# A change to a kernel

A Trainium2 kernel in raw Bass. Each change is traced through the code before it is run; then its result is given, and at the end why.

## The inputs

From the reference program:

~~~python
kernel_name = 'mk_adaln_d2_jaxref_r4_f7faf7'
~~~

The reference program's inputs, by name, type and shape:

~~~text
L0_attn_x: float32 [8, 512, 256]
L0_attn_Wqkv: float32 [768, 256]
L0_attn_Wproj: float32 [256, 256]
L0_attn_bproj: float32 [256]
L0_ffn_centroids: float32 [8, 256]
L0_ffn_ln_g: float32 [8, 256]
L0_ffn_ln_b: float32 [8, 256]
L0_ffn_w1: float32 [8, 1024, 256]
L0_ffn_b1: float32 [8, 1024]
L0_ffn_w2: float32 [8, 256, 1024]
L0_ffn_b2: float32 [8, 256]
L0_c: float32 [8, 256]
L0_wmod: float32 [256, 1536]
L1_attn_Wq: float32 [256, 256]
L1_attn_Wk: float32 [256, 256]
L1_attn_Wv: float32 [256, 256]
L1_attn_Wfc: float32 [256, 256]
L1_ffn_Wg: float32 [256, 8]
L1_ffn_W1: float32 [8, 256, 512]
L1_ffn_W2: float32 [8, 512, 256]
L1_c: float32 [8, 256]
L1_wmod: float32 [256, 1536]
~~~

## The kernel

This version passes the check below. Parts that the changes do not touch are left out, as marked.

~~~python
from contextlib import ExitStack
import numpy as np
import concourse.bass as bass
from concourse import mybir
ALU = mybir.AluOpType
ACT = mybir.ActivationFunctionType
AX = mybir.AxisListType
F32 = mybir.dt.float32
I32 = mybir.dt.int32
U32 = mybir.dt.uint32
P = 128
B, S, D = 8, 512, 256
T = B * S
NT = T // P
TB = S // P
C = D // P
H, HD = 16, 16
E = 8
F0, F1 = 1024, 512
NTILE = NT + E - 1
CAP = T // E
LN_EPS = 1e-5
ATT_EPS = 1e-6
PROB_BITS = 30
SA, CA, GA, SB_, CB, GB = range(6)
def constants():
    p = np.arange(P)
    ident = np.eye(P)
    before = (p[:, None] < p[None, :])
    ones = np.ones((P, P))
    blocks = (p[:, None] // HD == p[None, :] // HD)
    iota_e = np.tile(np.arange(E) - E, (P, 1))
# ... lines 33 to 38 stand in the diff
    with ctx:
        def sbuf(name, cols, dt=F32):
            return ctx.enter_context(nc.sbuf_tensor(name, [P, cols], dt))
        def sem(name):
            return ctx.enter_context(nc.semaphore(name))
        x = sbuf("x", NT * D)
        rows = sbuf("rows", NT * D)
        wlo = sbuf("wlo", 16384)
        whi = sbuf("whi", 16384)
        cst = sbuf("cst", N_CONST)
        vs = sbuf("vs", TB * C * (P + 1))
        key = sbuf("key", NT * E)
        slot_i = sbuf("slot_i", NT, I32)
        weight = sbuf("weight", NT)
        modT = sbuf("modT", 2 * 12 * B)
        tile_expert = sbuf("tile_expert", NTILE + 1, I32)
        st = sbuf("st", TB * 6)
        mv = sbuf("mv", TB * 2)
        rstd = sbuf("rstd", TB)
# ... lines 58 to 64 stand in the diff
        modT4 = modT[:, :].rearrange("p (l j b) -> p l j b", l=2, b=B)
        vs4 = vs[:, :].rearrange("p (k c n) -> p k c n", k=TB, c=C)
        ident, before, ones, blocks = (cst[:, i * P:(i + 1) * P] for i in range(4))
        iota_e = cst[:, 4 * P:4 * P + E]
        restart = cst[:, 4 * P + E:4 * P + E + E * NT]
        tile_no = cst[:, N_CONST - NTILE - 1:N_CONST]
        mean_of = mv[:, :].rearrange("p (k s) -> p k s", s=2)[:, :, 0]
        var_of = mv[:, :].rearrange("p (k s) -> p k s", s=2)[:, :, 1]
        class Carve:
            def __init__(self, region):
                self.region, self.at = region, 0
            def __call__(self, cols, dt=F32):
                ap = self.region[:, self.at:self.at + cols]
                self.at += cols
                assert self.at <= self.region.shape[1], self.at
                return ap if dt is F32 else ap.bitcast(dt)
        mod_d = nc.dram_tensor("mod_rows", [B, 2 * 6 * D], F32).ap()
        slots_in = nc.dram_tensor("slots_in", [NTILE * P, D], F32).ap()
        slots_out = nc.dram_tensor("slots_out", [NTILE * P, D], F32).ap()
        s_x, s_cst, s_w1, s_w2, s_wa, s_modbc = (sem(n) for n in ("s_x", "s_cst", "s_w1", "s_w2", "s_wa", "s_modbc"))
        s_zero, s_scat, s_l1w, s_bias = (sem(n) for n in ("s_zero", "s_scat", "s_l1w", "s_bias"))
        class Chain:
            def __init__(self, eng, name):
                self.eng, self.sem, self.base, self.n, self.off = eng, sem(name), 0, 0, 0
            def put(self, ins):
                ins.then_inc(self.sem, 1)
                self.n += 1
                return ins
            def sync(self):
                self.eng.wait_ge(self.sem, self.off + (self.base + self.n))
            def do(self, ins):
                self.put(ins)
                self.sync()
            def loop(self, i, per):
                self.base, self.n, self.off, self.per = self.base + self.n, 0, i * per, per
            def end(self, times):
                assert self.n == self.per, f"marks in the body: {self.n}, not {self.per}"
                self.base, self.n, self.off = self.base + self.n * times, 0, 0
        def settle(eng):
            eng.nop(nofuse=True)
        def bc_mid(ap, n):
            return ap.unsqueeze(1).broadcast_to([ap.shape[0], n, ap.shape[1]])
        def bc_last(ap, n):
            return ap.unsqueeze(2).broadcast_to([ap.shape[0], ap.shape[1], n])
        cv = Carve(whi)
# ... lines 110 to 117 left out
        s_c, s_e, s_sc, s_mm, s_mr, s_md, s_z = (sem(n) for n in ("s_c", "s_e", "s_sc", "s_mm", "s_mr", "s_md", "s_z"))
        with nc.Block() as block:
            @block.sync
            def _(eng):
# ... lines 122 to 124 left out
                eng.dma_start(x3, a["x"].rearrange("(t p) d -> p t d", p=P)).then_inc(s_x, 16)
                eng.wait_ge(s_z, 1)
                eng.dma_start(slots_in.rearrange("(j p) d -> p j d", p=P), bc_mid(zeros, NTILE)).then_inc(s_zero, 16)
                eng.dma_start(wlo[:, :], a["w1"]).then_inc(s_w1, 16)
                eng.wait_ge(s_mr, 1)
                eng.dma_start(mod_d, mr[0:B, :]).then_inc(s_md, 16)
# ... lines 131 to 133 left out
            def _(eng):
                eng.wait_ge(s_c, 32)
                eng.activation(sgm, cT, ACT.Exp, scale=-1.0).then_inc(s_e, 1)
            @block.vector
            def _(eng):
# ... lines 139 to 145 left out
                eng.tensor_tensor(cT, cT, sgm, ALU.mult).then_inc(s_sc, 1)
# ... lines 147 to 162 left out
                eng.memset(small[:, 0:1], 0.0).then_inc(s_mr, 1)
# ... lines 164 to 178 left out
        def stats(eng, ch, tiles):
            settle(eng)
            for k, ap in enumerate(tiles):
                ch.put(eng.bn_stats(st[:, 6 * k:6 * k + 6], ap))
            ch.sync()
            settle(eng)
            for k in range(len(tiles)):
                last = eng.bn_aggr(mv[:, 2 * k:2 * k + 2], st[:, 6 * k:6 * k + 6])
            return last
        def normalize(eng, ch, outs, ins):
            ch.do(eng.reciprocal(rstd[:, :], rstd[:, :]))
            for k, (o, i) in enumerate(zip(outs, ins)):
                last = eng.tensor_scalar(o, i, mv[:, 2 * k:2 * k + 1], rstd[:, k:k + 1], ALU.subtract, ALU.mult)
            return last
        def stddev(eng):
            return eng.activation(rstd[:, :], var_of, ACT.Sqrt, bias=eps_t[:, :])
        cv = Carve(whi)
        modbc = cv(B * 4 * D).rearrange("p (b j d) -> p b j d", b=B, d=D)
# ... lines 197 to 200 left out
        hT = cv(C * S).rearrange("p (c n) -> p c n", c=C)
# ... lines 202 to 207 left out
        oT = fk.rearrange("p (c n) -> p c n", c=C)
# ... lines 209 to 211 left out
        extra = sbuf("extra", 4 * P)
# ... lines 213 to 221 left out
        with nc.Block() as block:
            @block.sync
            def _(eng):
                eng.dma_start(wqkv, a["wqkv0"]).then_inc(s_wa, 16)
                eng.dma_start(wproj, a["wproj0"]).then_inc(s_wa, 16)
                eng.dma_start(cent, a["cent"]).then_inc(s_wa, 16)
                eng.dma_start(bproj, a["bproj"].partition_broadcast(P)).then_inc(s_wa, 16)
                load_modbc(eng, [(0, GA), (0, CB), (0, SB_), (0, GB)])
                eng.wait_ge(s_wa, 64)
                eng.wait_ge(s_modbc, 64)
            @block.vector
            def _(eng):
# ... lines 234 to 238 left out
                with eng.Fori(0, B) as b:
                    ch.loop(b, 30)
                    xt = [x3[:, bass.ds(b * TB + k, 1), :].rearrange("p o d -> p (o d)") for k in range(TB)]
# ... lines 242 to 274 left out
                    def mb(j):
                        return modbc[:, bass.ds(b, 1), j, :].broadcast_to([P, TB, D])
# ... lines 277 to 373 left out
        cv = Carve(whi)
        onehot, eqx, rank, tt, incl, tmp = (cv(NT * E) for _ in range(6))
        gtx, thr_b, sel = (cv(NT * E) for _ in range(3))
        mx, amin, anyt = cv(NT), cv(NT), cv(NT)
# ... lines 378 to 417 left out
        def scatter_rows(eng, first):
            for t in range(NT):
                eng.indirect_dma_start(slots_in, bass.IndirectOffsetOnAxis(slot_i[:, t:t + 1].bitcast(U32), 0), rows3[:, t, :], None,
                                       bounds_check=NTILE * P - 1, oob_is_err=False).then_inc(s_scat, 16)
# ... lines 422 to 425 left out
            def _(eng):
                ch = Chain(eng, "s_vp")
                choose(eng, ch).then_inc(p_one, 1)
                eng.wait_ge(p_pre, 1)
                place(eng, ch)
                eng.memset(small[:, 0:1], 0.0).then_inc(p_plan, 1)
                eng.wait_ge(p_exp, 1)
                ch.do(eng.tensor_scalar(weight[:, :], weight[:, :], 1.0, None, ALU.add))
                ch.do(eng.reciprocal(weight[:, :], weight[:, :]))
            @block.scalar
            def _(eng):
                eng.wait_ge(p_one, 1)
                eng.activation(weight[:, :], mx, ACT.Exp, scale=-1.0).then_inc(p_exp, 1)
            @block.tensor
            def _(eng):
                eng.wait_ge(p_one, 1)
                prefix_pe(eng, onehot).then_inc(p_pre, 1)
            @block.gpsimd
            def _(eng):
                eng.wait_ge(p_plan, 1)
                scatter_rows(eng, 0)
        class Tile:
            def __init__(self, i, at):
                self.j, self.par, self.pairs = i * 2 + at, at % 2, i + at // 2
                self.static = isinstance(i, int)
            def after(self, n):
                return not self.static or self.j >= n
        def pipeline(eng, stages, head, count=NTILE):
            def step(i, at):
                for lag, stage in stages:
                    if not isinstance(i, int) or 0 <= at - lag < count:
                        stage(Tile(i, at - lag))
            for at in range(head):
                step(0, at)
            pairs = (count - head) // 2
# ... lines 461 to 465 left out
        def expert_stage(tag, cv, w_up, w_down, nf, prep_in, hidden_act, finish, waits):
# ... lines 467 to 473 left out
            s_in = [sem(f"{tag}_in{i}") for i in range(2)]
            s_st = [sem(f"{tag}_st{i}") for i in range(2)]
# ... lines 476 to 478 left out
            head = 6
            def expert_of(eng, t):
                return eng.value_load(tile_expert[0:1, bass.ds(t.j, 1)], min_val=0, max_val=E - 1)
            with nc.Block() as block:
                @block.sync
                def _(eng):
                    waits(eng, "sync")
                    def load(t):
                        if t.after(2):
                            eng.wait_ge(e_["tin"], t.j - 1)
                        eng.dma_start(xin[t.par], in_d[bass.ds(t.j, 1)].rearrange("o p d -> p (o d)")).then_inc(s_in[t.par], 16)
                    pipeline(eng, [(0, load)], head)
                @block.gpsimd
                def _(eng):
                    def store(t):
                        eng.wait_ge(e_["out"], t.j + 1)
                        eng.dma_start(out_d[bass.ds(t.j, 1)].rearrange("o p d -> p (o d)"), fout[t.par]).then_inc(s_st[t.par], 16)
                    pipeline(eng, [(3, store)], head)
                    for par in range(2):
                        eng.wait_ge(s_st[par], 16 * ((NTILE + 1 - par) // 2))
                @block.tensor
                def _(eng):
                    waits(eng, "tensor")
                    def turn_in(t):
                        eng.wait_ge(s_in[t.par], (t.pairs + 1) * 16)
# ... lines 504 to 538 left out
                def _(eng):
                    waits(eng, "scalar")
                    def act_in(t):
# ... lines 542 to 546 left out
                        prep_in(eng, e, inT[t.par], b_in).then_inc(e_["inT"], 1)
                    def act_hidden(t):
# ... lines 549 to 553 left out
                        hidden_act(eng, e, hidT[t.par], b_tr).then_inc(e_["act"], 1)
                    pipeline(eng, [(0, act_in), (2, act_hidden)], head)
                @block.vector
                def _(eng):
# ... lines 558 to 565 left out
                    def out_rows(t):
                        e = expert_of(eng, t)
                        eng.wait_ge(e_["dn"], t.j + 1)
                        if t.after(2):
                            eng.wait_ge(s_st[t.par], t.pairs * 16)
                        finish(eng, e, fout[t.par], b_dn[t.par]).then_inc(e_["out"], 1)
                    pipeline(eng, [(1, copy_hidden), (3, out_rows)], head)
        cv = Carve(rows)
# ... lines 574 to 577 left out
        def waits0(eng, who):
            if who == "sync":
# ... lines 580 to 583 left out
                eng.dma_start(b2bc, a["b2"].unsqueeze(0).broadcast_to([P, E, D])).then_inc(s_bias, 16)
            else:
                eng.wait_ge(s_bias, 64)
                if who == "tensor":
                    eng.wait_ge(s_w1, 16)
                    eng.wait_ge(s_w2, 16)
        def prep0(eng, e, dst, bank):
            for c in range(C):
                last = eng.activation(dst[:, c * P:(c + 1) * P], bank[:, c * P:(c + 1) * P], ACT.Identity,
                                      scale=g0T[:, c, bass.ds(e, 1)], bias=be0T[:, c, bass.ds(e, 1)])
            return last
        def relu0(eng, e, dst, banks):
            for f in range(F0 // P):
                last = eng.activation(dst[:, f * P:(f + 1) * P], banks[f // 4][:, (f % 4) * P:(f % 4 + 1) * P], ACT.Relu,
                                      bias=b1T[:, f, bass.ds(e, 1)])
            return last
        def finish0(eng, e, dst, bank):
# ... lines 601 to 780 stand in the diff
                ch.do(eng.tensor_reduce(mx, key3, AX.X, ALU.max))
                eng.tensor_tensor(key3, key3, bc_last(mx, E), ALU.subtract).then_inc(q_sub, 1)
                eng.wait_ge(q_exp, 1)
                ch.do(eng.tensor_reduce(mx, key3, AX.X, ALU.add))
                ch.do(eng.reciprocal(mx, mx))
                ch.do(eng.tensor_tensor(key3, key3, bc_last(mx, E), ALU.mult))
                ch.put(eng.memset(thr, 0))
                ch.put(eng.memset(bit, 1 << (PROB_BITS - 1)))
                ch.sync()
                with eng.Fori(0, PROB_BITS) as i:
                    ch.loop(i, 5)
                    ch.do(eng.tensor_tensor(cand, thr, bit, ALU.bitwise_or))
                    ch.do(eng.tensor_tensor(te(tmp), key3, bc_mid(cand_f, NT), ALU.is_ge))
                    eng.tensor_reduce(part, te(tmp).rearrange("p t e -> p e t"), AX.X, ALU.add).then_inc(q_part, 1)
                    eng.wait_ge(q_cnt, i + 1)
                    ch.do(eng.scalar_tensor_tensor(add_i, ps[0][:, 0:E], float(CAP), bit, ALU.is_ge, ALU.mult))
# ... lines 797 to 801 left out
                eng.tensor_reduce(part, te(gtx).rearrange("p t e -> p e t"), AX.X, ALU.add).then_inc(q_gt, 1)
                eng.tensor_tensor(te(sel), key3, bc_mid(thr_f, NT), ALU.is_equal).then_inc(q_eq, 1)
# ... lines 804 to 821 left out
                eng.memset(small[:, 0:1], 0.0).then_inc(q_plan, 1)
            @block.scalar
            def _(eng):
                eng.wait_ge(q_sub, 1)
                eng.activation(key[:, :], key[:, :], ACT.Exp).then_inc(q_exp, 1)
            @block.tensor
            def _(eng):
                with eng.Fori(0, PROB_BITS) as i:
                    eng.wait_ge(q_part, i + 1)
                    eng.matmul(ps[0][:, 0:E], ones, part, start=True, stop=True).then_inc(q_cnt, 1)
                eng.wait_ge(q_gt, 1)
                eng.matmul(ps[2][:, 0:E], ones, part, start=True, stop=True)
                eng.wait_ge(q_eq, 1)
                prefix_pe(eng, sel).then_inc(q_pe, 1)
                eng.wait_ge(q_one, 1)
                prefix_pe(eng, onehot).then_inc(q_pre, 1)
            @block.gpsimd
            def _(eng):
                eng.wait_ge(q_plan, 1)
                scatter_rows(eng, NT)
        def waits1(eng, who):
            if who == "tensor":
                eng.wait_ge(s_l1w, 32)
# ... lines 845 to 850 left out
        expert_stage("f1", Carve(rows), wlo[:, 0:8192].rearrange("p (e c n) -> p e c n", e=E, c=C),
                     wlo[:, 8192:16384].rearrange("p (e f n) -> p e f n", e=E, n=D), F1 // P, prep1, gelu1, finish1, waits1)
        cv = Carve(whi)
        gb1 = cv(B * D).rearrange("p (b d) -> p b d", b=B)
        fr = [cv(D) for _ in range(TB)]
        z_gb, z_gi, z_f, z_out = (sem("z_" + n) for n in "gb gi f out".split())
        z_gat = [sem(f"z_gat{k}") for k in range(TB)]
        with nc.Block() as block:
            @block.sync
            def _(eng):
                eng.dma_start(gb1, mod_rows4[:, 1, GB, :].unsqueeze(0).broadcast_to([P, B, D])).then_inc(z_gb, 16)
                out_b = a["out"].rearrange("(b k p) d -> b p k d", k=TB, p=P)
                with eng.Fori(0, B) as b:
                    eng.wait_ge(z_f, b * TB + (TB + 1))
                    eng.dma_start(out_b[bass.ds(b, 1)].rearrange("o p k d -> p (o k) d"), x3[:, bass.ds(b * TB, TB), :]).then_inc(z_out, 16)
                eng.wait_ge(z_out, 16 * B)
            @block.gpsimd
            def _(eng):
                with eng.Fori(0, B) as b:
                    for k in range(TB):
                        eng.wait_ge(z_f, b * TB + 1)
                        eng.tensor_copy(idx[k % 2][:, :], slot_i[:, bass.ds(b * TB + k, 1)]).then_inc(z_gi, 1)
                        eng.wait_ge(z_gi, b * TB + (k + 1))
                        settle(eng)
                        eng.indirect_dma_start(fr[k], None, slots_out, bass.IndirectOffsetOnAxis(idx[k % 2][:, :].bitcast(U32), 0),
                                               bounds_check=NTILE * P - 1, oob_is_err=False).then_inc(z_gat[k], 16)
# ... lines 877 to 879 left out
            def _(eng):
                ch = Chain(eng, "s_vz")
                eng.memset(small[:, 0:1], 0.0).then_inc(z_f, 1)
                eng.wait_ge(z_gb, 16)
                with eng.Fori(0, B) as b:
                    ch.loop(b, TB)
                    for k in range(TB):
# ... lines 887 to 890 left out
                        eng.tensor_tensor(xk, xk, fr[k], ALU.add).then_inc(z_f, 1)
                    ch.end(B)
def kernel(L0_attn_x, L0_attn_Wqkv, L0_attn_Wproj, L0_attn_bproj, L0_ffn_centroids, L0_ffn_ln_g, L0_ffn_ln_b,
# ... lines 894 to 903 left out
    arrays = {
        "x": np.asarray(L0_attn_x).reshape(T, D),
        "wqkv0": k_major(turned(L0_attn_Wqkv)),
        "wproj0": k_major(turned(L0_attn_Wproj)),
        "bproj": np.asarray(L0_attn_bproj),
        "cent": k_major(turned(L0_ffn_centroids)),
        "ln_gT": k_major(turned(L0_ffn_ln_g)),
        "ln_bT": k_major(turned(L0_ffn_ln_b)),
        "w1": k_major(turned(L0_ffn_w1)).reshape(P, -1),
        "b1T": k_major(turned(L0_ffn_b1)),
        "w2": k_major(turned(L0_ffn_w2)).reshape(P, -1),
        "b2": np.asarray(L0_ffn_b2),
        "cT": np.stack([k_major(turned(L0_c)), k_major(turned(L1_c))], 1).reshape(P, -1),
        "wmod": np.stack([k_major(L0_wmod), k_major(L1_wmod)], 1),
        "wqkv1": np.concatenate([k_major(turned(w)) for w in (L1_attn_Wq, L1_attn_Wk, L1_attn_Wv)], 2),
        "wfc": k_major(turned(L1_attn_Wfc)),
        "wg": k_major(L1_ffn_Wg),
# ... lines 921 to 926 stand in the diff
    for name, arr in arrays.items():
        arr = np.ascontiguousarray(arr)
        feed["in_" + name] = arr
        aps[name] = nc.dram_tensor("in_" + name, arr.shape, mybir.dt.from_np(arr.dtype), kind="ExternalInput").ap()
    aps["out"] = nc.dram_tensor("out", [T, D], F32, kind="ExternalOutput").ap()
    two_layer_kernel(nc, aps)
    r = run_bass_kernel_spmd(nc, [feed], core_ids=[0])
    return r.results[0]["out"].reshape(B, S, D)
~~~

## The check

Each version is built for the chip and then run in the instruction-level simulator with its race detector on. The run must end, and the outputs must be finite and agree with the reference within bounds. A version can fail by a data race, a semaphore race, a deadlock, NaN or inf, wrong values, a read of memory that it has not written, or a refusal by the build. The simulator fills memory that was never written with NaN and refuses most reads of bytes that still belong to an earlier tile.

## Change 1, to the kernel above

~~~diff
--- before.py
+++ after.py
@@ -33,6 +33,9 @@
     restart = np.tile((np.arange(E * NT) % NT != 0), (P, 1))
     tile_no = np.tile(np.arange(NTILE + 1), (P, 1))
     return np.concatenate([ident, before, ones, blocks, iota_e, restart, tile_no], 1).astype(np.float32)
+def other_token():
+    own = (np.arange(P)[:, None] // 16 % 2 == np.arange(32)[None, :] // 16)
+    return np.where(own, 0.0, -1e30).astype(np.float32)
 N_CONST = 4 * P + E + E * NT + NTILE + 1
 def two_layer_kernel(nc, a, dbg=None):
     ctx = ExitStack()
@@ -58,7 +61,8 @@
         small = sbuf("small", 64)
         eps_t = sbuf("eps_t", 1)
         idx = [sbuf(f"idx{i}", 1, I32) for i in range(2)]
-        ps = [ctx.enter_context(nc.psum_tensor(f"ps{i}", [P, 512], F32)) for i in range(8)]
+        psall = ctx.enter_context(nc.psum_tensor("psall", [P, 8 * 512], F32))
+        ps = [psall[:, i * 512:(i + 1) * 512] for i in range(8)]
         x3 = x[:, :].rearrange("p (t d) -> p t d", d=D)
         rows3 = rows[:, :].rearrange("p (t d) -> p t d", d=D)
         key3 = key[:, :].rearrange("p (t e) -> p t e", e=E)
@@ -601,180 +605,312 @@
             return eng.tensor_tensor(dst, bank[:, 0:D], b2bc[:, bass.ds(e, 1), :].rearrange("p o d -> p (o d)"), ALU.add)
         expert_stage("f0", cv, wlo[:, :].rearrange("p (e c n) -> p e c n", e=E, c=C),
                      whi[:, :].rearrange("p (e f n) -> p e f n", e=E, n=D), F0 // P, prep0, relu0, finish0, waits0)
+        GR = P // 8
         cv = Carve(whi)
         modbc = cv(B * 4 * D).rearrange("p (b j d) -> p b j d", b=B, d=D)
         wqkv1 = cv(C * 3 * D).rearrange("p (c n) -> p c n", c=C)
         wfc = cv(C * D).rearrange("p (c n) -> p c n", c=C)
         wg = cv(C * E).rearrange("p (c e) -> p c e", c=C)
-        qkv = [cv(3 * D) for _ in range(TB)]
-        prod = cv(8 * H * HD)
-        score = vs[:, 0:D]
-        attn_o = vs[:, D:2 * D]
-        fin = [vs[:, 2 * D:3 * D], vs[:, 3 * D:4 * D]]
-        hTk = extra[:, 0:C * P]
-        oTk = extra[:, C * P:2 * C * P]
-        nk = cv(D)
-        mx1, rs1 = small[:, 0:H], small[:, H:2 * H]
-        cnames = "f mv std n nT hT qk qkv mxs ex o oT oTs pr mv2 std2 h hTT hTs lg lgc gi"
-        cv_ = {n: sem("c_" + n) for n in cnames.split()}
+        mask = cv(32)
+        ebd = [cv(GR * P).rearrange("p (g n) -> p g n", g=GR) for _ in range(2)]
+        hTk, oTk, n1 = cv(D), cv(D), cv(D)
+        sc = cv(GR * 32)
+        qkT = cv(4 * P)
+        cw = Carve(wlo)
+        cw(8192)
+        qk16 = cw(4 * 8 * P).rearrange("p (n t) -> p n t", n=4 * 8)
+        qg = cw(H * P).rearrange("p (t h) -> p t h", t=P)
+        h1s, h1T, tmp1, tmp2 = cw(D), cw(D), cw(D), cw(D)
+        vp = [cw(GR * (HD + 1)).rearrange("p (g n) -> p g n", g=GR) for _ in range(2)]
+        fin = [vs[:, 0:D], vs[:, D:2 * D]]
+        vrow, orow = vs[:, 2 * D:3 * D], vs[:, 3 * D:4 * D]
+        oc = extra[:, 0:D].rearrange("p (g d) -> p g d", g=GR)
+        ln1, ln2 = ((small[:, o:o + 6], small[:, o + 6:o + 8], small[:, o + 8:o + 9]) for o in (0, 16))
+        mx1, rs1 = small[:, 32:48], small[:, 48:64]
+        b_s = psall[:, 0:4 * 512].rearrange("p (g n) -> p g n", g=GR)
+        b_qk, b_turn, b_o, b_v = ps[4], ps[5], ps[6], ps[7]
+        b_pv = b_o[:, 0:GR * (HD + 1)].rearrange("p (g n) -> p g n", g=GR)
+        b_lg = b_o[:, 480:480 + E]
+        b_pr = b_v[:, D:2 * D]
+        qk_d = [nc.dram_tensor(f"qk_turn{i}", [4 * P, P], F32).ap() for i in range(2)]
+        v_d = [nc.dram_tensor(f"v_turn{i}", [P, D], F32).ap() for i in range(2)]
+        o_d = [nc.dram_tensor(f"o_turn{i}", [P, D], F32).ap() for i in range(2)]
+        class Token:
+            def __init__(self, i, at):
+                self.t, self.par, self.pairs, self.b = i * 4 + at, at % 2, i * 2 + at // 2, i + at // 4
+                self.static = isinstance(i, int)
+            def after(self, n):
+                return not self.static or self.t >= n
+        def token_pipeline(eng, stages):
+            head = 8
+            def step(i, at):
+                for lag, stage in stages:
+                    if not isinstance(i, int) or 0 <= at - lag < NT:
+                        stage(Token(i, at - lag))
+            for at in range(head):
+                step(0, at)
+            with eng.Fori(0, (NT - head) // 4) as i:
+                for k in range(4):
+                    step(i, head + k)
+            for at in range(NT, NT + max(lag for lag, _ in stages)):
+                step(0, at)
+        names = "f mv1 rs1 n nT hT qkv qke qo ss comp msk sub ex et pv oc tO oT pr mv2 rs2 h h1r tH h1T lg key gi"
+        c_ = {n: sem("c_" + n) for n in names.split()}
         s_gat = [sem(f"s_gat{i}") for i in range(2)]
+        s_qst, s_qld, s_vld, s_ost, s_old = (sem(n) for n in ("s_qst", "s_qld", "s_vld", "s_ost", "s_old"))
+        s_vone, s_ebz = sem("s_vone"), sem("s_ebz")
         with nc.Block() as block:
             @block.sync
             def _(eng):
                 eng.dma_start(wqkv1, a["wqkv1"]).then_inc(s_wa, 16)
                 eng.dma_start(wfc, a["wfc"]).then_inc(s_wa, 16)
                 eng.dma_start(wg, a["wg"]).then_inc(s_wa, 16)
+                eng.dma_start(mask, a["mask"]).then_inc(s_wa, 16)
                 load_modbc(eng, [(0, GB), (1, GA), (1, CB), (1, SB_)])
                 eng.dma_start(wlo[:, 0:8192], a["W1"]).then_inc(s_l1w, 16)
-                eng.dma_start(wlo[:, 8192:16384], a["W2"]).then_inc(s_l1w, 16)
-                eng.wait_ge(s_wa, 112)
+                def turn_qkv(t):
+                    eng.wait_ge(c_["qke"], t.t + 1)
+                    eng.dma_start(qk_d[t.par].rearrange("(c p) t -> p c t", p=P), qkT.rearrange("p (c t) -> p c t", c=4)).then_inc(s_qst, 16)
+                    if t.after(2):
+                        eng.wait_ge(s_vld, t.t * 16 - 16)
+                    eng.dma_start(v_d[t.par], vrow).then_inc(s_qst, 16)
+                    eng.wait_ge(s_qst, t.t * 32 + 32)
+                    if t.after(1):
+                        eng.wait_ge(c_["ss"], t.t)
+                    eng.dma_start(qk16[0:HD], qk_d[t.par].rearrange("(n d) t -> d n t", d=HD)).then_inc(s_qld, 16)
+                def load_v(t):
+                    if t.after(2):
+                        eng.wait_ge(c_["pv"], t.t - 1)
+                    else:
+                        eng.wait_ge(s_vone, 1)
+                    eng.dma_start(vp[t.par][:, :, 0:HD], v_d[t.par].rearrange("(g t) (h d) -> (t h) g d", g=GR, d=HD)
+                                  ).then_inc(s_vld, 16)
+                def turn_o(t):
+                    eng.wait_ge(c_["oc"], t.t + 1)
+                    eng.dma_start(o_d[t.par].rearrange("(g t) (h d) -> (t h) g d", g=GR, d=HD), oc).then_inc(s_ost, 16)
+                    eng.wait_ge(s_ost, t.t * 16 + 16)
+                    if t.after(1):
+                        eng.wait_ge(c_["tO"], t.t)
+                    eng.dma_start(orow, o_d[t.par]).then_inc(s_old, 16)
+                token_pipeline(eng, [(1, turn_qkv), (2, load_v), (4, turn_o)])
+            @block.gpsimd
+            def _(eng):
+                eng.memset(vp[0][:, :, HD:HD + 1], 1.0)
+                eng.memset(vp[1][:, :, HD:HD + 1], 1.0).then_inc(s_vone, 1)
+                eng.memset(ebd[0], 0.0)
+                eng.memset(ebd[1], 0.0).then_inc(s_ebz, 1)
+                eng.wait_ge(s_wa, 128)
+                def gather(t):
+                    if t.after(2):
+                        eng.wait_ge(c_["f"], t.t - 1)
+                    eng.tensor_copy(idx[t.par][:, :], slot_i[:, bass.ds(t.t, 1)]).then_inc(c_["gi"], 1)
+                    eng.wait_ge(c_["gi"], t.t + 1)
+                    settle(eng)
+                    eng.indirect_dma_start(fin[t.par], None, slots_out, bass.IndirectOffsetOnAxis(idx[t.par][:, :].bitcast(U32), 0),
+                                           bounds_check=NTILE * P - 1, oob_is_err=False).then_inc(s_gat[t.par], 16)
+                def mask_scores(t):
+                    eng.wait_ge(c_["comp"], t.t + 1)
+                    s3 = sc.rearrange("p (g n) -> p g n", n=32)
+                    eng.tensor_tensor(s3, s3, bc_mid(mask, GR), ALU.add).then_inc(c_["msk"], 1)
+                token_pipeline(eng, [(0, gather), (3, mask_scores)])
+            @block.vector
+            def _(eng):
+                ch = {}
                 eng.wait_ge(s_modbc, 128)
-            @block.gpsimd
-            def _(eng):
-                with eng.Fori(0, B) as b:
-                    for k in range(TB):
-                        eng.wait_ge(cv_["f"], b * TB + max(k, 1))
-                        eng.tensor_copy(idx[k % 2][:, :], slot_i[:, bass.ds(b * TB + k, 1)]).then_inc(cv_["gi"], 1)
-                        eng.wait_ge(cv_["gi"], b * TB + (k + 1))
-                        settle(eng)
-                        eng.indirect_dma_start(fin[k % 2], None, slots_out, bass.IndirectOffsetOnAxis(idx[k % 2][:, :].bitcast(U32), 0),
-                                               bounds_check=NTILE * P - 1, oob_is_err=False).then_inc(s_gat[k % 2], 16)
-            @block.vector
-            def _(eng):
-                ch = Chain(eng, "s_vc")
-                eng.memset(small[:, 2 * H:2 * H + 1], 0.0).then_inc(cv_["f"], 1)
-                eng.wait_ge(s_modbc, 128)
-                with eng.Fori(0, B) as b:
-                    ch.loop(b, 70)
-                    xt = [x3[:, bass.ds(b * TB + k, 1), :].rearrange("p o d -> p (o d)") for k in range(TB)]
-                    def mb(j):
-                        return modbc[:, bass.ds(b, 1), j, :].rearrange("p o d -> p (o d)")
-                    for k in range(TB):
-                        eng.wait_ge(s_gat[k % 2], b * 32 + (k // 2 + 1) * 16)
-                        ch.do(eng.scalar_tensor_tensor(nk, fin[k % 2], weight[:, bass.ds(b * TB + k, 1)], mb(0), ALU.mult, ALU.mult))
-                        eng.tensor_tensor(xt[k], xt[k], nk, ALU.add).then_inc(cv_["f"], 1)
-                        eng.wait_ge(cv_["f"], b * TB + (k + 2))
-                    stats(eng, ch, xt).then_inc(cv_["mv"], 1)
-                    eng.wait_ge(cv_["std"], b + 1)
-                    ch.do(eng.reciprocal(rstd[:, :], rstd[:, :]))
-                    for k in range(TB):
-                        if k:
-                            eng.wait_ge(cv_["nT"], b * TB + k)
-                        eng.tensor_scalar(nk, xt[k], mv[:, 2 * k:2 * k + 1], rstd[:, k:k + 1], ALU.subtract, ALU.mult).then_inc(cv_["n"], 1)
-                    for k in range(TB):
-                        eng.wait_ge(cv_["qkv"], b * TB + (k + 1))
-                        q3, k3, v3 = (qkv[k][:, i * D:(i + 1) * D].rearrange("p (h d) -> p h d", d=HD) for i in range(3))
-                        G = 8
-                        for g in range(H // G):
-                            pr4 = prod.rearrange("p (h t d) -> p h t d", h=G, t=H)
-                            ch.do(eng.tensor_tensor(pr4, q3[:, g * G:(g + 1) * G, :].unsqueeze(2).broadcast_to([P, G, H, HD]),
-                                                    k3.unsqueeze(1).broadcast_to([P, G, H, HD]), ALU.mult))
-                            ch.do(eng.tensor_reduce(score[:, g * G * H:(g + 1) * G * H], prod.rearrange("p (n d) -> p n d", d=HD), AX.X, ALU.add))
-                        s3 = score.rearrange("p (h t) -> p h t", t=H)
-                        ch.do(eng.tensor_reduce(mx1, s3, AX.X, ALU.max))
-                        eng.tensor_tensor(s3, s3, bc_last(mx1, H), ALU.subtract).then_inc(cv_["mxs"], 1)
-                        eng.wait_ge(cv_["ex"], b * TB + (k + 1))
-                        ch.do(eng.tensor_reduce(rs1, s3, AX.X, ALU.add))
-                        ch.do(eng.reciprocal(rs1, rs1))
-                        if k:
-                            eng.wait_ge(cv_["oT"], b * TB + k)
-                        for g in range(H // G):
-                            pr4 = prod.rearrange("p (h d t) -> p h d t", h=G, t=H)
-                            ch.do(eng.tensor_tensor(pr4, s3[:, g * G:(g + 1) * G, :].unsqueeze(2).broadcast_to([P, G, HD, H]),
-                                                    v3.rearrange("p t d -> p d t").unsqueeze(1).broadcast_to([P, G, HD, H]), ALU.mult))
-                            ch.do(eng.tensor_reduce(attn_o[:, g * G * HD:(g + 1) * G * HD], prod.rearrange("p (n t) -> p n t", t=H), AX.X, ALU.add))
-                        o3 = attn_o.rearrange("p (h d) -> p h d", d=HD)
-                        eng.tensor_tensor(o3, o3, bc_last(rs1, HD), ALU.mult).then_inc(cv_["o"], 1)
-                        eng.wait_ge(cv_["pr"], b * TB + (k + 1))
-                        ch.do(eng.tensor_tensor(nk, ps[4][:, 0:D], mb(1), ALU.mult))
-                        ch.do(eng.tensor_tensor(xt[k], xt[k], nk, ALU.add))
-                    stats(eng, ch, xt).then_inc(cv_["mv2"], 1)
-                    eng.wait_ge(cv_["std2"], b + 1)
-                    rb = rows3[:, bass.ds(b * TB, TB), :]
-                    ch.put(normalize(eng, ch, [rows3[:, bass.ds(b * TB + k, 1), :].rearrange("p o d -> p (o d)") for k in range(TB)], xt))
-                    ch.sync()
-                    mb4 = lambda j: modbc[:, bass.ds(b, 1), j, :].broadcast_to([P, TB, D])
-                    ch.do(eng.tensor_tensor(rb, rb, mb4(2), ALU.mult))
-                    ch.do(eng.tensor_tensor(rb, rb, mb4(3), ALU.add))
-                    for k in range(TB):
-                        if k:
-                            eng.wait_ge(cv_["hTT"], b * TB + k)
-                        settle(eng)
-                        eng.tensor_copy(nk, rows3[:, bass.ds(b * TB + k, 1), :].rearrange("p o d -> p (o d)")).then_inc(cv_["h"], 1)
-                    eng.wait_ge(cv_["lg"], b * TB + TB)
+                s_d = {n: sem("cd_" + n) for n in "t1 x1 b1 t2 x2 b2 n2a n2b mx rc".split()}
+                def then(t, name, ins):
+                    ins.then_inc(s_d[name], 1)
+                    eng.wait_ge(s_d[name], t.t + 1)
+                def xt(t):
+                    return x3[:, bass.ds(t.t, 1), :].rearrange("p o d -> p (o d)")
+                def mb(t, j):
+                    return modbc[:, bass.ds(t.b, 1), j, :].rearrange("p o d -> p (o d)")
+                def moments(t, ln, names, done):
                     settle(eng)
-                    ch.put(eng.tensor_copy(key3[:, bass.ds(b * TB, TB), :].rearrange("p k e -> p (k e)"), ps[6][:, 0:TB * E]))
-                    ch.sync()
-                    ch.end(B)
+                    then(t, names, eng.bn_stats(ln[0], xt(t)))
+                    settle(eng)
+                    eng.bn_aggr(ln[1], ln[0]).then_inc(c_[done], 1)
+                def add_experts(t):
+                    eng.wait_ge(s_gat[t.par], t.pairs * 16 + 16)
+                    then(t, "t1", eng.scalar_tensor_tensor(tmp1, fin[t.par], weight[:, bass.ds(t.t, 1)], mb(t, 0), ALU.mult, ALU.mult))
+                    eng.tensor_tensor(xt(t), xt(t), tmp1, ALU.add).then_inc(c_["f"], 1)
+                    eng.wait_ge(c_["f"], t.t + 1)
+                    moments(t, ln1, "b1", "mv1")
+                def add_attention(t):
+                    eng.wait_ge(c_["pr"], t.t + 1)
+                    then(t, "t2", eng.tensor_tensor(tmp2, b_pr, mb(t, 1), ALU.mult))
+                    then(t, "x2", eng.tensor_tensor(xt(t), xt(t), tmp2, ALU.add))
+                    moments(t, ln2, "b2", "mv2")
+                def norm1(t):
+                    eng.wait_ge(c_["rs1"], t.t + 1)
+                    if t.after(1):
+                        eng.wait_ge(c_["nT"], t.t)
+                    eng.tensor_scalar(n1, xt(t), ln1[1][:, 0:1], ln1[2], ALU.subtract, ALU.mult).then_inc(c_["n"], 1)
+                def norm2(t):
+                    eng.wait_ge(c_["rs2"], t.t + 1)
+                    if t.after(1):
+                        eng.wait_ge(c_["h1r"], t.t)
+                        eng.wait_ge(c_["tH"], t.t)
+                    then(t, "n2a", eng.tensor_scalar(h1s, xt(t), ln2[1][:, 0:1], ln2[2], ALU.subtract, ALU.mult))
+                    then(t, "n2b", eng.tensor_tensor(h1s, h1s, mb(t, 2), ALU.mult))
+                    eng.tensor_tensor(h1s, h1s, mb(t, 3), ALU.add).then_inc(c_["h"], 1)
+                def keep_logits(t):
+                    eng.wait_ge(c_["lg"], t.t + 1)
+                    settle(eng)
+                    eng.tensor_copy(key3[:, bass.ds(t.t, 1), :].rearrange("p o e -> p (o e)"), b_lg).then_inc(c_["key"], 1)
+                def sub_max(t):
+                    s3 = sc.rearrange("p (g n) -> p g n", n=32)
+                    eng.wait_ge(c_["msk"], t.t + 1)
+                    then(t, "mx", eng.tensor_reduce(mx1, s3, AX.X, ALU.max))
+                    eng.tensor_tensor(s3, s3, bc_last(mx1, 32), ALU.subtract).then_inc(c_["sub"], 1)
+                def turn_exp(t):
+                    eng.wait_ge(c_["ex"], t.t + 1)
+                    if t.after(2):
+                        eng.wait_ge(c_["pv"], t.t - 1)
+                    else:
+                        eng.wait_ge(s_ebz, 1)
+                    for q in range(4):
+                        rows_q = slice(32 * q, 32 * q + 32)
+                        last = eng.transpose(ebd[t.par][rows_q, :, 32 * q:32 * q + 32], sc[rows_q, :].rearrange("p (g n) -> p g n", n=32))
+                    last.then_inc(c_["et"], 1)
+                def divide(t):
+                    eng.wait_ge(c_["pv"], t.t + 1)
+                    if t.after(1):
+                        eng.wait_ge(s_ost, t.t * 16)
+                    then(t, "rc", eng.reciprocal(rs1, b_pv[:, :, HD]))
+                    eng.tensor_tensor(oc, b_pv[:, :, 0:HD], bc_last(rs1, HD), ALU.mult).then_inc(c_["oc"], 1)
+                token_pipeline(eng, [(7, keep_logits), (1, add_experts), (6, add_attention), (1, norm1), (6, norm2),
+                                     (3, sub_max), (3, turn_exp), (4, divide)])
             @block.scalar
             def _(eng):
-                with eng.Fori(0, B) as b:
-                    eng.wait_ge(cv_["mv"], b + 1)
-                    stddev(eng).then_inc(cv_["std"], 1)
-                    for k in range(TB):
-                        eng.wait_ge(cv_["nT"], b * TB + (k + 1))
-                        if k:
-                            eng.wait_ge(cv_["qk"], b * TB + k)
-                        settle(eng)
+                s_l = [sem("ca_l1"), sem("ca_l2")]
+                def rstd_of(t, n, ln, mv_name, done):
+                    eng.wait_ge(c_[mv_name], t.t + 1)
+                    eng.activation(ln[2], ln[1][:, 1:2], ACT.Ln, bias=eps_t[:, :]).then_inc(s_l[n], 1)
+                    eng.wait_ge(s_l[n], t.t + 1)
+                    eng.activation(ln[2], ln[2], ACT.Exp, scale=-0.5).then_inc(c_[done], 1)
+                def rstd1(t):
+                    rstd_of(t, 0, ln1, "mv1", "rs1")
+                def rstd2(t):
+                    rstd_of(t, 1, ln2, "mv2", "rs2")
+                def shift_h(t):
+                    eng.wait_ge(c_["nT"], t.t + 1)
+                    if t.after(1):
+                        eng.wait_ge(c_["qkv"], t.t)
+                    settle(eng)
+                    for c in range(C):
+                        last = eng.activation(hTk[:, c * P:(c + 1) * P], b_turn[:, c * P:(c + 1) * P], ACT.Identity,
+                                              scale=modT4[:, 1, 2 * CA + c, bass.ds(t.b, 1)], bias=modT4[:, 1, 2 * SA + c, bass.ds(t.b, 1)])
+                    last.then_inc(c_["hT"], 1)
+                def copy_oT(t):
+                    eng.wait_ge(c_["tO"], t.t + 1)
+                    if t.after(1):
+                        eng.wait_ge(c_["pr"], t.t)
+                    eng.activation(oTk, b_turn[:, D:2 * D], ACT.Copy).then_inc(c_["oT"], 1)
+                def compact(t):
+                    eng.wait_ge(c_["ss"], t.t + 1)
+                    if t.after(1):
+                        eng.wait_ge(c_["et"], t.t)
+                    for q in range(4):
+                        rows_q = slice(32 * q, 32 * q + 32)
+                        last = eng.activation(sc[rows_q, :].rearrange("p (g n) -> p g n", n=32), b_s[rows_q, :, 32 * q:32 * q + 32], ACT.Copy)
+                    last.then_inc(c_["comp"], 1)
+                def order_q(t):
+                    eng.wait_ge(s_qld, t.t * 16 + 16)
+                    if t.after(1):
+                        eng.wait_ge(c_["ss"], t.t)
+                    eng.activation(qg[0:HD], qk16[0:HD, 0:H, :].rearrange("p h t -> p t h"), ACT.Copy).then_inc(c_["qo"], 1)
+                def keep_qkv(t):
+                    eng.wait_ge(c_["qkv"], t.t + 1)
+                    if t.after(1):
+                        eng.wait_ge(s_qst, t.t * 32)
+                    eng.activation(qkT, b_qk[:, :], ACT.Copy)
+                    eng.activation(vrow, b_v[:, 0:D], ACT.Copy).then_inc(c_["qke"], 1)
+                def keep_h(t):
+                    eng.wait_ge(c_["h"], t.t + 1)
+                    settle(eng)
+                    eng.activation(rows3[:, bass.ds(t.t, 1), :].rearrange("p o d -> p (o d)"), h1s, ACT.Copy).then_inc(c_["h1r"], 1)
+                    eng.wait_ge(c_["tH"], t.t + 1)
+                    if t.after(1):
+                        eng.wait_ge(c_["lg"], t.t)
+                    eng.activation(h1T, b_turn[:, 0:D], ACT.Copy).then_inc(c_["h1T"], 1)
+                def exps(t):
+                    eng.wait_ge(c_["sub"], t.t + 1)
+                    eng.activation(sc, sc, ACT.Exp, scale=HD ** -0.5).then_inc(c_["ex"], 1)
+                token_pipeline(eng, [(3, compact), (1, rstd1), (6, rstd2), (5, copy_oT), (1, shift_h), (2, order_q), (1, keep_qkv), (6, keep_h), (3, exps)])
+            @block.tensor
+            def _(eng):
+                eng.wait_ge(s_wa, 128)
+                def scores(t):
+                    eng.wait_ge(c_["qo"], t.t + 1)
+                    if t.after(1):
+                        eng.wait_ge(c_["comp"], t.t)
+                    for g in range(GR):
+                        q = qg[0:HD, 8 * g:8 * g + 8, :].rearrange("p t h -> p (t h)")
+                        k = qk16[0:HD, H:2 * H, 8 * g:8 * g + 8].rearrange("p h t -> p t h")
+                        last = eng.matmul(b_s[:, g, :], q, k, start=True, stop=True)
+                    last.then_inc(c_["ss"], 1)
+                def turn_n(t):
+                    eng.wait_ge(c_["n"], t.t + 1)
+                    if t.after(1):
+                        eng.wait_ge(c_["hT"], t.t)
+                    if t.after(6):
+                        eng.wait_ge(c_["h1T"], t.t - 5)
+                    for c in range(C):
+                        last = eng.transpose(b_turn[:, c * P:(c + 1) * P], n1[:, c * P:(c + 1) * P], ident)
+                    last.then_inc(c_["nT"], 1)
+                def turn_o(t):
+                    eng.wait_ge(s_old, t.t * 16 + 16)
+                    if t.after(1):
+                        eng.wait_ge(c_["oT"], t.t)
+                    for c in range(C):
+                        last = eng.transpose(b_turn[:, D + c * P:D + (c + 1) * P], orow[:, c * P:(c + 1) * P], ident)
+                    last.then_inc(c_["tO"], 1)
+                def qkv(t):
+                    eng.wait_ge(c_["hT"], t.t + 1)
+                    if t.after(1):
+                        eng.wait_ge(c_["qke"], t.t)
+                    for m in range(4):
                         for c in range(C):
-                            last = eng.activation(hTk[:, c * P:(c + 1) * P], ps[0][:, c * P:(c + 1) * P], ACT.Identity,
-                                                  scale=modT4[:, 1, 2 * CA + c, bass.ds(b, 1)], bias=modT4[:, 1, 2 * SA + c, bass.ds(b, 1)])
-                        last.then_inc(cv_["hT"], 1)
-                        eng.wait_ge(cv_["qk"], b * TB + (k + 1))
-                        eng.activation(qkv[k][:, 0:512], ps[1][:, :], ACT.Copy)
-                        eng.activation(qkv[k][:, 512:768], ps[2][:, 0:D], ACT.Copy).then_inc(cv_["qkv"], 1)
-                    for k in range(TB):
-                        eng.wait_ge(cv_["mxs"], b * TB + (k + 1))
-                        eng.activation(score, score, ACT.Exp, scale=HD ** -0.5).then_inc(cv_["ex"], 1)
-                        eng.wait_ge(cv_["oT"], b * TB + (k + 1))
-                        eng.activation(oTk, ps[3][:, 0:D], ACT.Copy).then_inc(cv_["oTs"], 1)
-                    eng.wait_ge(cv_["mv2"], b + 1)
-                    stddev(eng).then_inc(cv_["std2"], 1)
-                    for k in range(TB):
-                        eng.wait_ge(cv_["hTT"], b * TB + (k + 1))
-                        if k:
-                            eng.wait_ge(cv_["lg"], b * TB + k)
-                        eng.activation(hTk, ps[5][:, 0:D], ACT.Copy).then_inc(cv_["hTs"], 1)
-            @block.tensor
-            def _(eng):
-                eng.wait_ge(s_wa, 112)
-                with eng.Fori(0, B) as b:
-                    for k in range(TB):
-                        eng.wait_ge(cv_["n"], b * TB + (k + 1))
-                        for c in range(C):
-                            last = eng.transpose(ps[0][:, c * P:(c + 1) * P], nk[:, c * P:(c + 1) * P], ident)
-                        last.then_inc(cv_["nT"], 1)
-                        eng.wait_ge(cv_["hT"], b * TB + (k + 1))
-                        if k:
-                            eng.wait_ge(cv_["qkv"], b * TB + k)
-                        for n, (lo, hi) in enumerate(((0, 512), (512, 768))):
-                            for c in range(C):
-                                last = eng.matmul(ps[1 + n][:, 0:hi - lo], hTk[:, c * P:(c + 1) * P], wqkv1[:, c, lo:hi], start=c == 0, stop=c == C - 1)
-                        last.then_inc(cv_["qk"], 1)
-                    for k in range(TB):
-                        eng.wait_ge(cv_["o"], b * TB + (k + 1))
-                        for c in range(C):
-                            last = eng.transpose(ps[3][:, c * P:(c + 1) * P], attn_o[:, c * P:(c + 1) * P], ident)
-                        last.then_inc(cv_["oT"], 1)
-                        eng.wait_ge(cv_["oTs"], b * TB + (k + 1))
-                        for c in range(C):
-                            last = eng.matmul(ps[4][:, 0:D], oTk[:, c * P:(c + 1) * P], wfc[:, c, :], start=c == 0, stop=c == C - 1)
-                        last.then_inc(cv_["pr"], 1)
-                    for k in range(TB):
-                        eng.wait_ge(cv_["h"], b * TB + (k + 1))
-                        if k:
-                            eng.wait_ge(cv_["hTs"], b * TB + k)
-                        for c in range(C):
-                            last = eng.transpose(ps[5][:, c * P:(c + 1) * P], nk[:, c * P:(c + 1) * P], ident)
-                        last.then_inc(cv_["hTT"], 1)
-                        eng.wait_ge(cv_["hTs"], b * TB + (k + 1))
-                        for c in range(C):
-                            last = eng.matmul(ps[6][:, k * E:(k + 1) * E], hTk[:, c * P:(c + 1) * P], wg[:, c, :], start=c == 0, stop=c == C - 1)
-                        last.then_inc(cv_["lg"], 1)
+                            eng.matmul(b_qk[:, m * P:(m + 1) * P], wqkv1[:, c, m * P:(m + 1) * P], hTk[:, c * P:(c + 1) * P], start=c == 0, stop=c == C - 1)
+                    for c in range(C):
+                        last = eng.matmul(b_v[:, 0:D], hTk[:, c * P:(c + 1) * P], wqkv1[:, c, 2 * D:3 * D], start=c == 0, stop=c == C - 1)
+                    last.then_inc(c_["qkv"], 1)
+                def turn_h(t):
+                    eng.wait_ge(c_["h"], t.t + 1)
+                    for c in range(C):
+                        last = eng.transpose(b_turn[:, c * P:(c + 1) * P], h1s[:, c * P:(c + 1) * P], ident)
+                    last.then_inc(c_["tH"], 1)
+                def weigh(t):
+                    eng.wait_ge(c_["et"], t.t + 1)
+                    eng.wait_ge(s_vld, t.t * 16 + 16)
+                    if t.after(1):
+                        eng.wait_ge(c_["oc"], t.t)
+                    for g in range(GR):
+                        last = eng.matmul(b_pv[:, g, :], ebd[t.par][:, g, :], vp[t.par][:, g, :], start=True, stop=True)
+                    last.then_inc(c_["pv"], 1)
+                def project(t):
+                    eng.wait_ge(c_["oT"], t.t + 1)
+                    if t.after(1):
+                        eng.wait_ge(c_["mv2"], t.t)
+                    for c in range(C):
+                        last = eng.matmul(b_pr, oTk[:, c * P:(c + 1) * P], wfc[:, c, :], start=c == 0, stop=c == C - 1)
+                    last.then_inc(c_["pr"], 1)
+                def logits(t):
+                    eng.wait_ge(c_["h1T"], t.t + 1)
+                    if t.after(1):
+                        eng.wait_ge(c_["key"], t.t)
+                    for c in range(C):
+                        last = eng.matmul(b_lg, h1T[:, c * P:(c + 1) * P], wg[:, c, :], start=c == 0, stop=c == C - 1)
+                    last.then_inc(c_["lg"], 1)
+                token_pipeline(eng, [(1, turn_n), (5, turn_o), (1, qkv), (6, turn_h), (4, weigh), (5, project), (6, logits), (2, scores)])
         q_sub, q_exp, q_part, q_cnt, q_gt, q_ng, q_eq, q_pe, q_one, q_pre, q_plan = (
             sem("q_" + n) for n in "sub exp part cnt gt ng eq pe one pre plan".split())
         thr_f, cand_f = thr.bitcast(F32), cand.bitcast(F32)
         with nc.Block() as block:
+            @block.sync
+            def _(eng):
+                eng.dma_start(wlo[:, 8192:16384], a["W2"]).then_inc(s_l1w, 16)
             @block.vector
             def _(eng):
                 ch = Chain(eng, "s_vq")
@@ -921,6 +1057,7 @@
         "W1": k_major(L1_ffn_W1).reshape(P, -1),
         "W2": k_major(L1_ffn_W2).reshape(P, -1),
         "consts": constants(),
+        "mask": other_token(),
     }
     nc = bacc.Bacc("TRN2", target_bir_lowering=False, num_devices=1)
     aps, feed = {}, {}
~~~

### Trace

1. The hunks in order:
   - `other_token()` adds a [128,32] mask.
   - The eight `ps{i}` tensors become slices of one `psall` [128,4096].
   - The layer-1 attention block is replaced. It gains new carvings of `whi`, `wlo`, `vs`, `extra` and `small`, DRAM turn buffers `qk_d`, `v_d`, `o_d`, the `c_` semaphores, `Token`, and `token_pipeline` on five engines.
   - The W2 load moves to the next block.
   - `mask` joins the feed.

2. Space. In `whi`: 8192+1536+512+16+32+4096+768+512+512 = 16176 of 16384 columns. In `wlo`: 8192+4096+2048+1024+544 = 15904 of 16384. `vs` has 4·2·129 = 1032 columns, and 1024 are used. `psall` is 16 KiB per partition, all of PSUM. These fit.

3. W2 and the load counts. `wlo[:, 8192:16384]` now holds work buffers, so W2 waits for the next block. `s_l1w` still reaches 32, matching `eng.wait_ge(s_l1w, 32)`. `s_wa` gains one DMA: 64+4·16 = 128, matching both waits.

4. Pipeline trips. With NT=32 and head=8, `Fori` runs 6 trips of 4 steps. At i=0, `at` is 8..11, and at i=5, i*4+at is 28..31. The tail is steps 32..38, since the largest lag is 7. A lag-1 stage thus ends at step 32 with t=31, and `keep_logits` ends at step 38. The numbering is whole.

5. Are all bytes written before they are read? `turn_exp` fills only the diagonal 32×32 blocks of `ebd`. The rest comes from the gpsimd memsets behind `s_ebz`. The ones column of `vp` comes from the memsets behind `s_vone`. `qk16` and `qg` are used on partitions 0:16 only, all loaded. `mask` sits behind `s_wa` 128. Nothing unwritten is read.

6. Values. `b_s[:, g, :]` is (t h)×(t' h') for 8 tokens. `compact` keeps the 32 diagonal columns, and the mask drops the other token of the pair. The transposed exponentials are the stationary operand, and column HD yields the sum. Q heads are n=0..15 and K heads 16..31 in `qk_d`. The arithmetic agrees with the old attention.

7. Deadlock? At step s, PE `turn_n(s-1)` needs `norm1(s-1)`, which follows `add_attention(s-6)`, which needs `project(s-6)` of step s-1. ACT `copy_oT(s-5)` needs sync `turn_o(s-5)` of step s-1, fed by `divide(s-5)` of step s-1. Sync `turn_qkv(s-1)` needs `scores(s-2)` at the end of PE's step s, which needs `order_q(s-2)`, loaded in sync's step s-1. PE `logits(s-6)` needs ACT `keep_h(s-6)`, before which only step-s inputs already in reach are awaited. No cycle is found.

8. Single buffers. `sc` waits `c_["et"]`, `n1` waits `nT`, `hTk` waits `qkv`, `oTk` waits `pr`, `qkT` and `vrow` wait `s_qst` at t*32, `oc` waits `s_ost`, `orow` waits `tO`, `h1s` waits both `h1r` and `tH`. Byte by byte, each reuse has its guard.

9. Bank 5, `b_turn`, has `turn_n` and `turn_h` in columns 0:256 and `turn_o` in 256:512. Can PE write `turn_o(s-5)` during ACT's `shift_h(s-1)`? ACT runs `copy_oT(s-5)` first, which waits `tO`, so the transpose is done. Can it meet the earlier `keep_h`? `logits` on PE waited `h1T` in the step before. The bank is kept apart by those two lines.

10. Bank 7 holds `b_v` in columns 0:256 and `b_pr` in 256:512. In step s, PE runs `qkv(s-1)`, `turn_h(s-6)`, `weigh(s-4)`, `project(s-5)`. ACT's `eng.activation(vrow, b_v[:, 0:D], ACT.Copy)` for s-1 becomes ready once `qkv` reaches s. Is `project(s-5)` held until that read ends?
    - Its own waits are `oT` ≥ s-4 and `mv2` ≥ s-5. `copy_oT(s-5)` precedes `shift_h(s-1)` on ACT, hence precedes `keep_qkv`.
    - `turn_h` waits `h`, from DVE `norm2(s-6)`, which needs `rs2`, also earlier on ACT.
    - `weigh` waits `et` and `oc` of the preceding step, and `s_vld`.
    - None carries `qke` of s-1; on PE the wait for that stands only in the next `qkv`. `logits`, whose `h1T` wait would order it, comes after `project`.

    At step 5: `project(0)` writes bank 7, all quadrants, while `keep_qkv(4)` may read bank 7. The Trainium skill's PSUM page says two engines in one bank and quadrant collide even at disjoint columns. No wait separates them.

11. Bank 6 holds `b_pv` in columns 0:272 and `b_lg` in 480:488. In step s, PE does `weigh(s-4)`, then `project`, then `logits(s-6)`. DVE `divide(s-4)` reads `b_pv` after `pv`. `logits` waits `h1T` of s-6 and `key` of s-7. `divide` follows `turn_exp(s-3)`, hence ACT's `exps(s-3)`, hence `h1T`, but nothing makes it follow `lg` of s-6, and `logits` does not wait `oc` of s-4. The first such pair is step 6, `logits(0)` with `divide(2)`: another write and read of one bank without order.

12. The opposite pairs: `add_attention(s-6)` reads bank 7 before `qkv(s-1)` writes it, because `norm1(s-1)` follows it on DVE. `keep_logits(s-7)` likewise precedes `weigh(s-4)` through `norm1` and `turn_n`. Those close; steps 10 and 11 do not.

13. Shared DMA semaphore `s_vld`. In steady trips, `turn_qkv(t+2)` waits `s_vld` to t*16+16 before `load_v(t+1)`, so one load is in flight. At step 33, `turn_qkv` has ended. `load_v(31)` itself waits only `pv` ≥ 30. `weigh(30)` waits 31·16 = 496. The Trainium skill's DMA page warns of two DMAs in flight that share one semaphore. The `s_vld` wait between two loads is missing only in the tail.

14. Weighing. Values, space and progress hold. The bank overlaps begin at step 5 and recur in every steady trip. The overlap depends on timing, and a detector that compares bytes only would miss it. The forecast is an unordered PSUM bank access, first between `project` and `keep_qkv`.

Verdict before the run: it fails with a data race (chance of passing: 32 in 100).

### Result

The version failed with a data race.

~~~text
PsumBankConflict: PSUM bank conflict (core 0): PE WRITE(psall) and the earlier Activation READ(psall) both use PSUM bank 7, partitions 0-31, and nothing orders them: the earlier instruction is Activation instruction #577 and engine PE is only synchronized with Activation instructions through #574.
Prior Instruction I-4497 : ACT Activation out=[dt.float32@vs_set+512:[[1032, 128], [1, 256]]] in=[dt.float32@psall_set+3584:[[4096, 128], [1, 256]], 0, 1, 0] func=ActivationFunctionType.Copy  update:S[c_qke]++1
Current Instruction I-5139 :  PE Matmult wait:S[c_oT]>=1 out=[dt.float32@psall_set+3840:[[4096, 128], [1, 256]]] in=[dt.float32@whi_set+9728:[[16384, 128], [1, 256]], dt.float32@whi_set+14640:[[16384, 128], [1, 128]]] start_tensor_calc=True stop_tensor_calc=False tile_size=(128, 128) tile_position=(0, 0) 
~~~

## Trying a fix

Step 10 found it: I-4497 is `keep_qkv` reading `b_v`, I-5139 is `project` writing `b_pr`, both in bank 7. `project` must wait `qke` for token t+4. Step 11 needs a wait, as does tail `turn_h` against `copy_oT` in bank 5; step 13 gets one too.

~~~diff
--- before.py
+++ after.py
@@ -642,4 +642,6 @@
             def after(self, n):
                 return not self.static or self.t >= n
+            def upto(self, n):
+                return min(self.t + n, NT) if self.static else self.t + n
         def token_pipeline(eng, stages):
             head = 8
@@ -680,4 +682,6 @@
                     eng.dma_start(qk16[0:HD], qk_d[t.par].rearrange("(n d) t -> d n t", d=HD)).then_inc(s_qld, 16)
                 def load_v(t):
+                    if t.after(1):
+                        eng.wait_ge(s_vld, t.t * 16)
                     if t.after(2):
                         eng.wait_ge(c_["pv"], t.t - 1)
@@ -878,4 +882,5 @@
                     last.then_inc(c_["qkv"], 1)
                 def turn_h(t):
+                    eng.wait_ge(c_["oT"], t.upto(2))
                     eng.wait_ge(c_["h"], t.t + 1)
                     for c in range(C):
@@ -894,4 +899,5 @@
                     if t.after(1):
                         eng.wait_ge(c_["mv2"], t.t)
+                    eng.wait_ge(c_["qke"], t.upto(5))
                     for c in range(C):
                         last = eng.matmul(b_pr, oTk[:, c * P:(c + 1) * P], wfc[:, c, :], start=c == 0, stop=c == C - 1)
@@ -901,4 +907,5 @@
                     if t.after(1):
                         eng.wait_ge(c_["key"], t.t)
+                    eng.wait_ge(c_["oc"], t.upto(3))
                     for c in range(C):
                         last = eng.matmul(b_lg, h1T[:, c * P:(c + 1) * P], wg[:, c, :], start=c == 0, stop=c == C - 1)
~~~

Each bank write now follows the same step's read: `project` after `keep_qkv`, `logits` after `divide`, `turn_h` after `copy_oT`; `load_v` follows the previous load. The awaited stages need only PE work placed before the new waits, so no cycle appears, and `upto` caps tail counts at NT=32. The remaining risk is a fault later than step 5 that the first stop hid, such as a wrong value or a register shortage. Chance of passing: 79 in 100.

The patched version passed the check.

The run confirms that the patched version passes the whole check, steps 5 to 38 included; it was not run on a chip. The `qke` wait in `project` cures the reported fault. The waits in `logits`, `turn_h` and `load_v` were never tested alone. The first stop could not have hidden a register shortage, as the try has it: registers are settled in the build, which comes before the run. `project` gives up its overlap with `keep_qkv`, and `logits` its overlap with `divide`. In steady trips the `turn_h` and `load_v` waits repeat order that `qkv` and `turn_qkv` already give.

## Why change 1 failed

The rule is bank by quadrant, not byte, as the Trainium skill's PSUM page and the message both have it. A TensorE write and a ScalarE read there at once raise `PSUM_COLLISION`, and the read mostly returns wrong data. A run on a chip would go wrong whenever the two overlap in time. In the earlier kernel the V evacuation read `ps[2]` and the projection wrote `ps[4]`, so the banks differed.

The trace in hindsight. Step 10 decided it, naming the exact pair.

Step 9 is false where it says "The bank is kept apart by those two lines." At step 33 `qkv` has ended. `turn_h(27)` waits only `h`, and `copy_oT(28)` comes after `rstd2(27)` on ACT, so nothing orders them in bank 5. No run showed this pair; the patched version orders it by the `oT` wait in `turn_h`.

Step 4's "The tail is steps 32..38" holds only for vector. Scalar and tensor end at 37, sync at 35, gpsimd at 34.

Step 12's "through `norm1` and `turn_n`" fails from step 33; there `turn_h`, through `norm2`, carries the order.

Step 11's bank 6 pair follows from the code, but the failing run stopped before it. The patched version orders it by the `oc` wait of `logits`. Step 7's progress, first shown only up to `project(0)`, holds to the end in the patched version, with its added waits.

To carry over. When a rewrite packs several results into one PSUM bank, list every access to each of its 32-partition quadrants by TensorE, ScalarE and VectorE, reads and writes alike, and find the wait that orders each pair from different engines, in the pipeline's tail as well as its steady trips.
